# A change to a kernel

A Trainium2 kernel in raw Bass for eight cores. Each change is traced through the code before it is run; then its result is given, and at the end why.

## The inputs

From the reference program:

~~~python
kernel_name = 'mk_decoder_preln_d2_seqx_r8_15be74'
~~~

The reference program's inputs, by name, type and shape, before any split over the cores:

~~~text
x: float32 [4, 256, 256]
ctx_1024: float32 [4, 256, 128]
L0_attn_w_q: float32 [256, 256]
L0_attn_w_k: float32 [256, 256]
L0_attn_w_v: float32 [256, 256]
L0_attn_w_o: float32 [256, 256]
L0_xattn_in_proj_w: float32 [256, 128]
L0_xattn_conv_w: float32 [256, 1, 4]
L0_xattn_conv_b: float32 [256]
L0_xattn_x_proj_w: float32 [40, 256]
L0_xattn_dt_proj_w: float32 [256, 8]
L0_xattn_dt_proj_b: float32 [256]
L0_xattn_A_log: float32 [256, 16]
L0_xattn_D: float32 [256]
L0_ffn_c_fc: float32 [256, 1024]
L0_ffn_c_proj: float32 [256, 1024]
L1_attn_key: float32 [2, 256, 256]
L1_attn_value: float32 [2, 256, 256]
L1_attn_Wqkv: float32 [768, 256]
L1_attn_Wproj: float32 [256, 256]
L1_attn_bproj: float32 [256]
L1_xattn_Wq: float32 [256, 2048]
L1_xattn_Wk: float32 [128, 2048]
L1_xattn_Wv: float32 [128, 2048]
L1_xattn_Wo: float32 [2048, 256]
L1_xattn_gq: float32 [128]
L1_xattn_gk: float32 [128]
L1_ffn_wg: float32 [32, 256]
L1_ffn_w1: float32 [32, 256, 96]
L1_ffn_v1: float32 [32, 256, 96]
L1_ffn_w2: float32 [32, 96, 256]
~~~

## The kernel

This version passes the check below. Parts that the changes do not touch are left out, as marked.

~~~python
from contextlib import ExitStack
import concourse.bass as bass
from concourse import mybir
F32 = mybir.dt.float32
BF16 = mybir.dt.bfloat16
I32 = mybir.dt.int32
F32R = mybir.dt.float32r
ALU = mybir.AluOpType
ACT = mybir.ActivationFunctionType
AX = mybir.AxisListType
P = 128
B, S, D = 4, 256, 256
T = B * S // P
KD = D // P
TOK = B * S
CD = 128
H, HD = 16, 16
NS, DR, TAPS = 16, 8, 4
CSEG = S + TAPS - 1
F = 1024
KF = F // P
NCORES = 8
OH = H // B
OW = OH * HD
WAC = 3 * OW
XH, XD = 16, 128
XW = XH * XD
E, EF, TOPK = 32, 96, 8
GE = 4
NG = E // GE
GW = GE * EF
GT = GW // P
EPS = 1e-5
SBANKS = (0, 1)
DECAY_BANKS = (3, 6)
PAIRS = P // (2 * HD)
WO_BANKS = (4, 5, 0, 1)
GATED_BANKS = (0, 1, 4, 5)
CONTEXT_BANKS = ((6, 7), (2, 3))
KT_BANKS = (4, 5, 4, 5, 2, 3, 2, 3)
XN_BANKS = {2: (0, 1, 6, 7), 3: (0, 1, 2, 3)}
MAGIC = 1.5 * 2.0 ** 23
ROOT_BITS = 0x5F1FFFF9
ROOT_STEP1, ROOT_PART = 2.38924456, 0.703952253
ROOT_STEP2 = (10 / (3 * ROOT_PART ** 2), 5 / ROOT_PART ** 4)
ROOT_FACTOR = ROOT_PART ** 5 * 3 / 8
NEG = -1e30
CPC = TAPS + 3 + NS
CREDIT = 4
class Own:
    def __init__(self, eng, sem):
        self.eng, self.sem, self.n = eng, sem, 0
    def __call__(self, ins):
        ins.then_inc(self.sem, 1)
        self.n += 1
        self.eng.wait_ge(self.sem, self.n)
def decoder(nc, a, out, b_scratch):
    with ExitStack() as ctx:
        def sb(name, shape, dt=F32):
            return ctx.enter_context(nc.sbuf_tensor(name, shape, dt))
        def sem(name):
            return ctx.enter_context(nc.semaphore(name))
        bank = [ctx.enter_context(nc.psum_tensor(f"bank{i}", [P, 512], F32)) for i in range(8)]
        X = sb("X", [P, T, D])
        XN = sb("XN", [P, T, D])
        ATT = XN
        XNT = sb("XNT", [P, KD, TOK])
        XQ = XNT[:, 0, :].bitcast(BF16).rearrange("p (t e) -> p t e", t=T)
        XQT = XNT[:, 1, :].bitcast(BF16).rearrange("p (k n) -> p k n", k=KD)
# ... lines 70 to 74 left out
        own_ = sb("own", [P, 8 + PAIRS])
# ... lines 76 to 81 left out
        QK = sb("QK", [P, 2, KD, TOK])
        QT, KT = QK[:, 0], QK[:, 1]
        ATTN = sb("ATTN", [P, 4224])
        V = ATTN[:, 0:2176].rearrange("p (t h d) -> p t h d", t=T, h=H)
        SBC = ATTN[:, 3200:4224]
        PR = sb("PR", [P, 2, 2, S])
        PT = sb("PT", [P, 2, 2, 2, P])
# ... lines 89 to 94 left out
        sw = sb("sw", [P, 6])
# ... lines 96 to 100 left out
        CTXP = sb("CTXP", [P, B * CSEG])
        CTX = CTXP.rearrange("p (b l) -> p b l", b=B)
        CF = sb("CF", [P, KD, F])
        CPT = sb("CPT", [P, KF, D], BF16)
        pch_xpw = sb("pch_xpw", [P, KD, CPC + DR + 3 * 2 * NS])
        pch, xpw = pch_xpw[:, :, 0:CPC], pch_xpw[:, :, CPC:]
        WA = sb("WA", [P, KD, WAC])
        WP = sb("WP", [P, KD, D])
# ... lines 109 to 112 left out
        UD = sb("UD", [P, 2, KD, TOK])
        U, DT = UD[:, 0], UD[:, 1]
        DTU = sb("DTU", [P, KD, TOK])
        Y = sb("Y", [P, KD, TOK])
        A2 = sb("A2", [P, KD, NS])
        xn_rows = XN[:].rearrange("p t e -> p (t e)")
        XR, BCF = xn_rows[0:3 * 2 * NS + DR, 0:TOK], xn_rows[0:3 * 2 * NS, TOK:]
# ... lines 120 to 123 left out
        QS = CPT[:].rearrange("p k n -> p (k n)").bitcast(F32)[:, 0:B * P].rearrange("p (b q) -> p b q", b=B)
        ATO = sb("ATO", [P, B * OH, HD])
        XO = sb("XO", [P, D])
        XNO = sb("XNO", [P, D])
        XT = sb("XT", [P, KD, P])
        rdo = sb("rdo", [P, B * OH])
        VV = ATTN[:, 0:2 * XW].rearrange("p (t n) -> p t n", t=2)
        WKV = QK[:].rearrange("p a k n -> p (a k n)").rearrange("p (w n) -> p w n", w=2)
        KTC = QK[:].rearrange("p a k n -> p (a k n)").rearrange("p (h s) -> p h s", h=XH)
        WO = UD[:].rearrange("p a k n -> p (a k n)").rearrange("p (h n) -> p h n", h=XH)
        QTC = sb("QTC", [P, XH, P])
        q_words = QTC[:].rearrange("p h q -> p (h q)")
        QO = X[:].rearrange("p t e -> p (t e)").rearrange("p (h b q) -> p h b q", h=OH, b=B)
        KRAW = [q_words, Y[:].rearrange("p k n -> p (k n)")]
        sqj = sb("sqj", [P, 2, 512])
        OT = sb("OT", [P, 2, 2, P])
        SG = QTC[:].rearrange("p h q -> p (h q)")[:, 0:2 * GW].rearrange("p (s n) -> p s n", s=2)
        HE = PR[:].rearrange("p a j s -> p (a j s)")[:, 0:2 * GW].rearrange("p (s n) -> p s n", s=2)
# ... lines 142 to 146 left out
        GL, GS, GR = sb("GL", [P, E]), sb("GS", [P, E]), sb("GR", [P, E])
        gw, gm, top8 = sb("gw", [P, E]), sb("gm", [P, 2]), sb("top8", [P, TOPK])
        turn = ExitStack()
        def shared(name, shape, dt=F32):
            return turn.enter_context(nc.sbuf_tensor(name, shape, dt))
        SEL = shared("SEL", [P, NS, P], BF16)
        shared("SEL_rest", [P, NS, P], BF16)
        QTO = shared("QTO", [P, KD, TOK])
        CP = shared("CP", [P, KF, D])
        da_mem = shared("da_mem", [P, KD * TOK])
        scan_mem = shared("scan_mem", [P, KD * TOK])
        PROD = shared("PROD", [P, 2, 2 * KD, S])
        BCH = shared("BCH", [96, TOK], BF16)
        BC = shared("BC", [P, TOK], BF16)
# ... lines 161 to 165 left out
        DBU = [x.rearrange("p (k n) -> p k n", k=KD) for x in (scan_mem[:, 0:TOK], q_words[:, 0:TOK])]
        ST = scan_mem[:, TOK:2 * TOK].rearrange("p (k n) -> p k n", k=KD)
        BROWS = (q_words[:, TOK:2 * TOK], da_mem[:, 0:TOK], da_mem[:, TOK:2 * TOK])
        KM = sqj[:].rearrange("p a n -> p (a n)").rearrange("p (v n) -> p v n", v=PAIRS)
        DECAY = [bank[i] for i in DECAY_BANKS]
# ... lines 171 to 173 left out
        TAPW, TAPT = taps[:, 0], taps[:, 1]
# ... lines 175 to 177 left out
        CFR = shared("CFR", [P, KD, F], F32R)
        WA2 = [shared(f"WA2_{j}", [P, KD, WAC], F32R) for j in range(2)]
        shared("DA_rest", [P, KD * TOK - 2 * KD * WAC])
        WQ = shared("WQ", [P, KD, XW])
        turn.close()
        ctx.enter_context(turn)
        GWORDS = 2 * KD * GW
        WEA = shared("WEA", [P, 4, GWORDS])
        W2A = shared("W2A", [P, 2048])
        WE = [WEA[:, g, :] for g in range(4)]
# ... lines 188 to 190 left out
        WE = [w.rearrange("p (w k n) -> p w k n", w=2, k=KD) for w in WE]
# ... lines 192 to 202 left out
        def ev(name):
            if name not in names:
                names[name] = sem(name)
            return names[name]
        RL = U.rearrange("p k n -> p (k n)").rearrange("p (s f) -> p s f", s=2)
        SQ = DT.rearrange("p k n -> p (k n)").rearrange("p (s f) -> p s f", s=2)
        QZ = DTU[:, 0, :].bitcast(BF16).rearrange("p (s f) -> p s f", s=2)
        HT = DTU[:, 1, :].bitcast(BF16).rearrange("p (s k n) -> p s k n", s=2, k=KF)
        @block.sync
        def _(sp):
            def get(name, dst):
                sp.dma_start(dst, a[name]).then_inc(load[name], 16)
            get("inw", inw[:])
            get("pch_xpw", pch_xpw[:])
# ... lines 217 to 264 left out
        def _(pool):
            own = Own(pool, own_p)
            pool.sem_inc(ev("y_acc"), CREDIT)
            def const(ins):
                ins.then_inc(consts, 1)
# ... lines 270 to 295 left out
            pool.memset(dtw[0:3 * 2 * NS, :], 0.0).then_inc(ev("sel"), 1)
            pool.wait_ge(ev("scales"), 1)
            for j in range(4):
                pool.tensor_scalar(T2f[:, j * KD * D:(j + 1) * KD * D], W0f[:, j * KD * D:(j + 1) * KD * D],
                                   sw[:, j:j + 1], MAGIC, ALU.mult, ALU.add).then_inc(ev("w0_scaled"), 1)
            pool.wait_ge(ev("xq"), 1)
            for t in range(T):
# ... lines 303 to 306 left out
            for j in range(4):
                pool.tensor_scalar(W0T[:, j].rearrange("p k o -> p (k o)"), T2f[:, j * KD * D:(j + 1) * KD * D], -MAGIC,
                                   1.0, ALU.add, ALU.mult).then_inc(ev("w0t"), 1)
            pool.wait_ge(load["own"], whole["own"])
# ... lines 311 to 317 left out
                pool.wait_ge(ev("sbc"), c + 1)
                for k in range(KD):
                    pool.wait_ge(ev("k_raw"), 2 * c + k + 1)
                    pool.tensor_tensor(KT[:, k, cs], KT[:, k, cs], SBC[:, cs], ALU.mult).then_inc(ev("k_out"), 1)
            def scan_inputs(m):
                n, half = m // 2, slice(m % 2 * 512, m % 2 * 512 + 512)
                pool.wait_ge(ev("b_row%d" % (n % len(BROWS))), 16 * (n // len(BROWS) + 1))
                if m >= 2:
                    pool.wait_ge(ev("scan"), CREDIT + 2 * (m - 2) + KD)
                pool.tensor_tensor(DBU[m % 2], DTU[:, :, half],
                                   BROWS[n % len(BROWS)][:, half].unsqueeze(1).broadcast_to([P, KD, 512]), ALU.mult
                                   ).then_inc(ev("dbu"), 1)
            def sum_states(m):
                pool.wait_ge(ev("cm"), CREDIT + m + 1)
                pool.wait_ge(ev("y_acc"), CREDIT + m)
                ys = Y[:, :, m % 2 * 512:m % 2 * 512 + 512]
                pool.tensor_tensor(ys, ys, PROD[:, m % 2].rearrange("p (k b) l -> p k (b l)", k=KD), ALU.add
                                   ).then_inc(ev("y_acc"), 1)
            pool.wait_ge(ev("dt_sum"), KD)
            half = slice(TOK // 2, TOK)
            pool.tensor_tensor(DTU[:, 0, half], DT[:, 0, half], U[:, 0, half], ALU.mult).then_inc(ev("dt_ready"), 1)
            pool.wait_ge(ev("dt_ready"), 2)
            scan_inputs(0)
            scan_inputs(1)
            for k in range(KD):
                own(pool.tensor_scalar(Y[:, k, :], U[:, k, :], pch[:, k, TAPS + 1:TAPS + 2], 1.0, ALU.mult, ALU.mult))
            for m in range(2 * NS):
                if m + 2 < 2 * NS:
                    scan_inputs(m + 2)
                sum_states(m)
            pool.wait_ge(ev("scales"), 2)
            for raw, dst, j in ((CP, CPT, 5), (CF, CFR, 4)):
                if j == 4:
                    pool.wait_ge(ev("ffn_w"), 1)
                own(pool.tensor_scalar(raw[:], raw[:], sw[:, j:j + 1], MAGIC, ALU.mult, ALU.add))
                own(pool.tensor_scalar(raw[:], raw[:], MAGIC + 1, MAGIC - 1, ALU.min, ALU.max))
                pool.tensor_scalar(dst[:], raw[:], -MAGIC, 1.0, ALU.add, ALU.mult).then_inc(ev("ffn_w"), 1)
            for i in range(T):
                pool.wait_ge(ev("sq_round"), i + 1)
                pool.tensor_scalar(co2[:, i:i + 1], rm[:, i:i + 1], 1.0 / 255.0, swi[:, 5:6], ALU.mult, ALU.mult)
                if i >= 2:
                    pool.wait_ge(ev("qz_t"), i - 1)
                pool.tensor_scalar(QZ[:, i % 2, :], SQ[:, i % 2, :], -MAGIC, 1.0, ALU.add, ALU.mult
                                   ).then_inc(ev("qz"), 1)
                pool.wait_ge(ev("rk"), 1)
                t, q = i // 4, i % 4
                keys = KRAW[t][:, q * 512:q * 512 + 512].rearrange("p (h d) -> p h d", h=4)
                norms = rk[:, t * XH + 4 * q:t * XH + 4 * q + 4].unsqueeze(2).broadcast_to([P, 4, XD])
                pool.tensor_tensor(keys, keys, norms, ALU.mult).then_inc(ev("kn"), 1)
                if i == 5:
                    pool.wait_ge(ev("w_hi"), 1)
                    pool.tensor_tensor(WA2[1][:], WA[:], WA2[0][:].bitcast(F32), ALU.subtract).then_inc(ev("w_lo"), 1)
        @block.scalar
        def _(act):
            for name in ("exp0", "pt0"):
                act.sem_inc(ev(name), CREDIT)
            for k in range(KD):
                act.wait_ge(ev("tap_t"), k + 1)
                act.activation(TAPT[:, k].rearrange("p j n -> p (j n)"), bank[k][:], ACT.Copy).then_inc(ev("tapt"), 1)
            act.wait_ge(load["w0"], whole["w0"])
            for j in range(4):
                act.activation(U.rearrange("p k n -> p (k n)")[:, j * KD * D:(j + 1) * KD * D],
                               W0f[:, j * KD * D:(j + 1) * KD * D],
                               ACT.Abs, accum_out=absW[:, j:j + 1]).then_inc(ev("abs_w"), 1)
            act.wait_ge(ev("abs_w"), 4)
            act.wait_ge(load["cf"], whole["cf"])
            act.activation(U.rearrange("p k n -> p (k n)"), CF[:].rearrange("p k n -> p (k n)"), ACT.Abs,
                           accum_out=absW[:, 4:5]).then_inc(ev("abs_w"), 1)
            act.wait_ge(ev("abs_w"), 5)
            act.wait_ge(load["cp"], whole["cp"])
            act.activation(U.rearrange("p k n -> p (k n)"), CP[:].rearrange("p k n -> p (k n)"), ACT.Abs,
                           accum_out=absW[:, 5:6]).then_inc(ev("abs_w"), 1)
            act.wait_ge(ev("abs_w"), 6)
            for c in range(2):
                for k in range(KD):
                    act.wait_ge(ev("conv_mm"), 2 * c + k + 1)
                    act.activation(U[:, k, c * 512:c * 512 + 512], bank[4 + 2 * c + k][:], ACT.Silu,
                                   bias=pch[:, k, TAPS:TAPS + 1]).then_inc(ev("u"), 1)
            def x_rows(c):
                act.wait_ge(ev("xp_mm"), c + 1)
                act.activation(XR[:, c * 512:c * 512 + 512], bank[4 + 2 * c][0:3 * 2 * NS + DR, :], ACT.Copy
                               ).then_inc(ev("xd"), 1)
            def magnitudes(c):
                act.wait_ge(ev("u"), 4)
                for k in range(KD):
                    act.wait_ge(ev("dt_mm"), 2 * c + k + 1)
                    act.activation(T1[:, k, c * 512:c * 512 + 512], bank[5 + 2 * c - k][:], ACT.Abs,
                                   bias=pch[:, k, TAPS + 2:TAPS + 3]).then_inc(ev("dt_abs"), 1)
            act.wait_ge(ev("xq"), T)
            x_rows(0)
            act.wait_ge(ev("xq_t"), 1)
            act.activation(XQT[:, 0, :], bank[0][:].bitcast(BF16), ACT.Copy).then_inc(ev("xqt"), 1)
            x_rows(1)
            magnitudes(0)
            for c in range(2):
                act.wait_ge(ev("sbc_mm"), c + 1)
                act.activation(SBC[:, c * 512:c * 512 + 512], bank[2 + c][:], ACT.Copy).then_inc(ev("sbc"), 1)
            magnitudes(1)
            act.wait_ge(ev("dt_abs"), 4)
            act.wait_ge(ev("w0t"), 4)
            act.activation(T2, T1, ACT.Exp, scale=-1.0).then_inc(ev("dt_exp"), 1)
            act.activation(A2[:], pch[:, :, TAPS + 3:], ACT.Exp).then_inc(ev("a_exp"), 1)
            for i in range(4):
                act.wait_ge(ev("qk_mm0"), 4 + i + 1)
                act.activation(KT[:, i % 2, i // 2 * 512:i // 2 * 512 + 512], bank[i][:], ACT.Copy, scale=swi[:, 1:2]
                               ).then_inc(ev("k_raw"), 1)
            act.wait_ge(ev("dt_exp"), 1)
            for k in range(KD):
                act.activation(T3[:, k, :], T2[:, k, :], ACT.Ln, bias=onesf[:, 0:1]).then_inc(ev("dt_ln"), 1)
            def values_out(i):
                act.wait_ge(ev("v_mm0"), i + 1)
                for j in range(2):
                    t = 2 * i + j
                    ins = act.activation(V[:, t, :, 0:HD], bank[2 + i][:, j * D:(j + 1) * D].rearrange(
                        "p (h d) -> p h d", h=H), ACT.Copy, scale=co[:, t:t + 1])
                ins.then_inc(ev("v_out0"), 1)
            def exponentials(b, u):
                g, nk = H * b + u, 1 + u % 2
                act.wait_ge(ev("mx0"), g + 1)
                act.wait_ge(ev("t_mm0"), CREDIT + g - 1)
                sbank = bank[SBANKS[u % len(SBANKS)]]
                for j in range(2):
                    ins = act.activation(PR[:, u % 2, j, 0:nk * P], sbank[:, j * S:j * S + nk * P], ACT.Exp,
                                         bias=mx[:, u % 4, j:j + 1])
                ins.then_inc(ev("exp0"), 1)
            def probs_out(b, u):
                g, nk = H * b + u, 1 + u % 2
                act.wait_ge(ev("t_mm0"), CREDIT + g + 1)
                act.wait_ge(ev("o_mm0"), CREDIT + g - 1)
                act.activation(PT[:, u % 2, :, 0:nk, :], bank[2][:].rearrange(
                    "p (j k q) -> p j k q", j=2, k=2)[:, :, 0:nk, :], ACT.Copy).then_inc(ev("pt0"), 1)
            def decay(m):
                half = slice(m % 2 * 512, m % 2 * 512 + 512)
                for k in range(KD):
                    act.wait_ge(ev("scan"), CREDIT + 2 * m + k - 1)
                    act.activation(DECAY[k][:].rearrange("p (b l) -> p b l", b=2)[:, :, 1:],
                                   DT[:, k, half].rearrange("p (b l) -> p b l", b=2)[:, :, 1:],
                                   ACT.Exp, scale=A2[:, k, m // 2:m // 2 + 1]).then_inc(ev("da"), 1)
            for i in range(4):
                values_out(i)
            act.wait_ge(ev("v_out0"), 4)
            act.wait_ge(ev("dt_relu"), 4)
            for k in range(KD):
                act.activation(DECAY[k][:].rearrange("p (b l) -> p b l", b=2)[:, :, 0], onesf[:, 0:2], ACT.Copy,
                               scale=0.0)
            def key_rows(n):
                b, hp = n // (H // 2), n % (H // 2)
                if n % (H // 2 * 2) == 0:
                    act.wait_ge(ev("k_out"), 2 + b)
                if n >= PAIRS:
                    act.wait_ge(ev("s_mm0"), CREDIT + 2 * (n - PAIRS) + 2)
                act.activation(KM[:, hp % PAIRS, :], KT[:, hp // PAIRS, b * S:(b + 1) * S], ACT.Copy,
                               scale=own_[:, 8 + hp % PAIRS:9 + hp % PAIRS]).then_inc(ev("km"), 1)
            key_rows(0)
            key_rows(1)
            act.wait_ge(ev("a_neg"), 1)
            act.wait_ge(ev("dt_ready"), 2)
            decay(0)
            for g in range(H * B):
                exponentials(g // H, g % H)
                if g >= 1:
                    probs_out((g - 1) // H, (g - 1) % H)
                if g % 2 == 0 and g // 2 + 2 < H // 2 * B:
                    key_rows(g // 2 + 2)
                if g % 2 == 0 and g:
                    decay(g // 2)
            probs_out(B - 1, H - 1)
            def context(u):
                t, q = u // 4, u % 4
                act.wait_ge(ev("cv_mm"), u + 1)
                act.activation(VV[:, t, q * 512:q * 512 + 512], bank[CONTEXT_BANKS[u % 2][1]][:], ACT.Copy)
                act.activation(KRAW[t][:, q * 512:q * 512 + 512], bank[CONTEXT_BANKS[u % 2][0]][:], ACT.Copy
                               ).then_inc(ev("ck_out"), 1)
                act.wait_ge(ev("ck_out"), u + 1)
                for j in range(4):
                    h = 4 * q + j
                    ins = act.activation(sqj[:, j % 2, j // 2 * XD:(j // 2 + 1) * XD], KRAW[t][:, h * XD:(h + 1) * XD],
                                         ACT.Square, accum_out=ssk[:, t * XH + h:t * XH + h + 1])
                ins.then_inc(ev("ssk"), 1)
                act.wait_ge(ev("ssk"), u + 1)
            act.wait_ge(ev("o_mm0"), CREDIT + 16 * B)
            context(0)
            act.wait_ge(ev("xq_t"), 3)
            act.activation(XQT[:, 0, :], bank[0][:].bitcast(BF16), ACT.Copy).then_inc(ev("xqt"), 1)
            def gates(half):
                if half == 0:
                    act.wait_ge(ev("y_acc"), CREDIT + 32)
                act.wait_ge(ev("ln1"), half + 1)
                for t in range(half * T // 2, (half + 1) * T // 2):
                    act.activation(T2.rearrange("p k n -> p (k n)")[:, t * D:(t + 1) * D], X[:, t, :], ACT.Silu,
                                   scale=ny[:, t:t + 1], bias=nt[:, t:t + 1]).then_inc(ev("sz"), 1)
            context(1)
            gates(0)
            context(2)
            gates(1)
            context(3)
            def high(L, half):
                for n in (2 * half, 2 * half + 1):
                    act.wait_ge(ev("xn_t"), 4 * (L - 2) + n + 1)
                    act.activation(XN2[0][:, n % 2, n // 2 * 512:n // 2 * 512 + 512], bank[XN_BANKS[L][n]][:], ACT.Copy
                                   ).then_inc(ev("xn_hi"), 1)
            act.wait_ge(ev("gated"), B)
            for u in range(4, 7):
                context(u)
            high(2, 0)
            context(7)
            for i in range(T + 2):
                if i == 3:
                    act.wait_ge(load["wa"], whole["wa"])
                    act.activation(WA2[0][:], WA[:], ACT.Copy).then_inc(ev("w_hi"), 1)
                if i < T:
                    act.wait_ge(ev("fc_mm"), i + 1)
                    if i >= 2:
                        act.wait_ge(ev("qz"), i - 1)
                    for c in range(2):
                        ins = act.activation(RL[:, i % 2, c * 512:c * 512 + 512], bank[2 * (i % 2) + c][:], ACT.Relu,
                                             scale=swi[:, 4:5])
                    ins.then_inc(ev("relu"), 1)
                    act.wait_ge(ev("relu"), i + 1)
# ... lines 537 to 539 left out
                if i >= 2:
# ... lines 541 to 544 left out
                    act.activation(HT[:, t % 2].rearrange("p k n -> p (k n)"), bank[4 + t % 2][:].bitcast(BF16),
                                   ACT.Copy).then_inc(ev("ht"), 1)
            act.wait_ge(ev("g2"), 1)
            def cross_keys_out(p):
                act.wait_ge(ev("kt_mm"), p + 1)
                act.activation(KTC[:, 2 * p:2 * p + 2, :].rearrange("p h s -> p (h s)"), bank[KT_BANKS[p]][:], ACT.Copy,
                               scale=g2[:]).then_inc(ev("kt_out"), 1)
            high(3, 0)
            for p in range(XH // 4):
                cross_keys_out(p)
            high(3, 1)
            for c in range(2):
                act.wait_ge(ev("kv_mm3"), c + 1)
                act.activation(KV3[:, c * 512:c * 512 + 512], bank[4 + c][:], ACT.Copy).then_inc(ev("kv_out3"), 1)
            def own_exp(u):
                act.wait_ge(ev("mx3"), u + 1)
                if u >= 2:
                    act.wait_ge(ev("t_mm3"), u - 1)
                for j in range(2):
                    ins = act.activation(PR[:, u % 2, j, :], bank[1 + u % 3][:, j * S:(j + 1) * S], ACT.Exp,
                                         bias=mx[:, u % 4, j:j + 1])
                ins.then_inc(ev("exp3"), 1)
            def own_probs_out(u):
                act.wait_ge(ev("t_mm3"), u + 1)
                if u >= 2:
                    act.wait_ge(ev("o_mm3"), u - 1)
                act.activation(PT[:, u % 2], bank[6 + u % 2][:].rearrange("p (j k q) -> p j k q", j=2, k=2), ACT.Copy
                               ).then_inc(ev("pt3"), 1)
            for u in range(8):
# ... lines 574 to 580 left out
            for c in range(4):
                act.wait_ge(ev("cq_mm"), c + 1)
                act.activation(QTC[:, 4 * c:4 * c + 4, :].rearrange("p h q -> p (h q)"), bank[4 + c][:], ACT.Copy
                               ).then_inc(ev("cq_out"), 1)
                if c >= 2:
                    act.wait_ge(ev("sq_mm"), c - 1)
                act.activation(sqj[:, c % 2, :], bank[4 + c][:], ACT.Square).then_inc(ev("cq_sq"), 1)
            def cross_exp(p):
                act.wait_ge(ev("cross_mx"), p + 1)
                if p >= 2:
                    act.wait_ge(ev("cross_t_mm"), p - 1)
                for j in range(2):
                    h = 2 * p + j
                    ins = act.activation(PR[:, p % 2, j, :], bank[(2, 3, 0)[p % 3]][:, j * S:(j + 1) * S], ACT.Exp,
                                         bias=nb[:, p % 4, j:j + 1], scale=rs[:, h:h + 1], accum_out=den[:, h:h + 1])
                ins.then_inc(ev("cross_exp"), 1)
            def cross_probs_out(p):
                act.wait_ge(ev("cross_t_mm"), p + 1)
                if p >= 2:
                    act.wait_ge(ev("cross_o_mm"), p - 1)
                act.activation(PT[:, p % 2], bank[4 + p % 2][:].rearrange("p (j k q) -> p j k q", j=2, k=2), ACT.Copy
                               ).then_inc(ev("cross_pt"), 1)
            def cross_heads_out(p):
                act.wait_ge(ev("cross_o_mm"), p + 1)
                if p >= 2:
                    act.wait_ge(ev("cross_y_mm"), p - 1)
                act.activation(OT[:, p % 2].rearrange("p j q -> p (j q)"), bank[6 + p % 2][:, 0:2 * P], ACT.Copy
                               ).then_inc(ev("cross_ot"), 1)
# ... lines 609 to 617 left out
            def silu(g):
                act.wait_ge(ev("moe_gu_mm"), g + 1)
                if g >= 2:
                    act.wait_ge(ev("moe_h"), g - 1)
                act.activation(SG[:, g % 2, :], bank[2 + 2 * (g % 2)][:, 0:GW], ACT.Silu).then_inc(ev("moe_sg"), 1)
            def hidden_out(g):
                act.wait_ge(ev("moe_t_mm"), g + 1)
                if g >= 2:
                    act.wait_ge(ev("moe_y_mm"), g - 1)
                act.activation(HT3[:, g % 2, :], bank[6 + g % 2][:, 0:GW], ACT.Copy).then_inc(ev("moe_ht"), 1)
            for g in range(NG + 1):
                if g < NG:
# ... lines 630 to 633 left out
        def _(dve):
            own = Own(dve, own_v)
            def inverse_root(src, mul, add, out_scale, v, y, t, i):
                c = (ROOT_FACTOR * out_scale) ** -2
                own(dve.tensor_scalar(v, src, mul * c, add * c, ALU.mult, ALU.add))
                own(dve.tensor_scalar(i, v.bitcast(I32), 1, None, ALU.arith_shift_right))
                own(dve.tensor_scalar(y.bitcast(I32), i, -1.0, float(ROOT_BITS), ALU.mult, ALU.add))
                own(dve.tensor_tensor(t, y, y, ALU.mult))
                own(dve.scalar_tensor_tensor(t, t, -1.0, v, ALU.mult, ALU.mult))
                own(dve.scalar_tensor_tensor(y, t, ROOT_STEP1, y, ALU.add, ALU.mult))
                own(dve.tensor_tensor(t, y, y, ALU.mult))
                own(dve.scalar_tensor_tensor(t, t, -1.0, v, ALU.mult, ALU.mult))
                own(dve.scalar_tensor_tensor(t, t, ROOT_STEP2[0], t, ALU.add, ALU.mult))
                return dve.scalar_tensor_tensor(y, t, ROOT_STEP2[1], y, ALU.add, ALU.mult)
            def sums(tiles):
                for t in tiles:
                    ins = dve.bn_stats(stats[:, t, :], X[:, t, :])
                own(ins)
                for t in tiles:
                    ins = dve.bn_aggr(mv[:, t, :], stats[:, t, :])
                own(ins)
            def deviations(tiles):
                ts = slice(tiles[0], tiles[-1] + 1)
                own(inverse_root(mv[:, ts, 1], 1.0, EPS, 1.0, nv[:, ts], ny[:, ts], nt[:, ts], ni[:, ts]))
            def normalise(event, tiles):
                for t in tiles:
                    dve.tensor_scalar(XN[:, t, :], X[:, t, :], mv[:, t, 0:1], ny[:, t:t + 1], ALU.subtract, ALU.mult
                                      ).then_inc(ev(event), 1)
            halves = (range(T // 2), range(T // 2, T))
            def quantise(src):
                own(dve.tensor_reduce(am[:], src[:], AX.X, ALU.max, apply_absolute_value=True))
                own(dve.tensor_scalar(am[:], am[:], EPS, None, ALU.max))
                own(dve.reciprocal(sx[:], am[:]))
                own(dve.tensor_scalar(sx[:], sx[:], 127.0, None, ALU.mult))
                own(dve.tensor_scalar(si[:], am[:], 1.0 / 127.0, None, ALU.mult))
                for t in range(T):
                    ins = dve.tensor_scalar(src[:, t, :], src[:, t, :], sx[:, t:t + 1], MAGIC, ALU.mult, ALU.add)
                own(ins)
                for t in range(T):
                    dve.tensor_scalar(XQ[:, t, :], src[:, t, :], MAGIC, 127.0, ALU.subtract, ALU.min
                                      ).then_inc(ev("xq"), 1)
            def xqt_high(n):
                dve.wait_ge(ev("xq_t"), n)
                dve.tensor_copy(XQT[:, 1, :], bank[1][:].bitcast(BF16)).then_inc(ev("xqt"), 1)
# ... lines 678 to 684 left out
            own(dve.tensor_scalar(swi[:, 0:4], bank[2][:, 0:4], 1.0 / (D * D), EPS, ALU.mult, ALU.max))
            dve.reciprocal(sw[:, 0:4], swi[:, 0:4]).then_inc(ev("scales"), 1)
            dve.wait_ge(ev("ln0"), T)
            quantise(XN)
# ... lines 689 to 691 left out
            dve.wait_ge(ev("w0_scaled"), 4)
            dve.tensor_scalar(T2f, T2f, MAGIC + 1, MAGIC - 1, ALU.min, ALU.max).then_inc(ev("w0_bound"), 1)
            xqt_high(2)
            def queries(i):
                dve.wait_ge(ev("qk_mm0"), i + 1)
                cs = slice(i // 2 * 512, i // 2 * 512 + 512)
                dve.scalar_tensor_tensor(QT[:, i % 2, cs], bank[i][:], cq[:, 0:1], SBC[:, cs], ALU.mult, ALU.mult
                                         ).then_inc(ev("q_raw"), 1)
            def b_and_c(c):
                cs = slice(c * 512, c * 512 + 512)
                dve.wait_ge(ev("xd"), c + 1)
                own(dve.tensor_copy(BCH[:, cs], XR[0:3 * 2 * NS, cs]))
                own(dve.scalar_tensor_tensor(BCF[:, cs], BCH[:, cs], cpart[:, 0:1], XR[0:3 * 2 * NS, cs],
                                             ALU.mult, ALU.add))
                own(dve.tensor_copy(BCH[:, cs], BCF[:, cs]))
                dve.scalar_tensor_tensor(BC[0:3 * 2 * NS, cs], BCH[:, cs], cpart[:, 1:2], BCF[:, cs], ALU.mult, ALU.add
                                         ).then_inc(ev("bc"), 1)
            def relu(c):
                for k in range(KD):
                    dve.wait_ge(ev("dt_abs"), 2 * c + k + 1)
                    dve.tensor_scalar(DT[:, k, c * 512:c * 512 + 512], bank[5 + 2 * c - k][:],
                                      pch[:, k, TAPS + 2:TAPS + 3], 0.0, ALU.add, ALU.max).then_inc(ev("dt_relu"), 1)
            dve.wait_ge(ev("sel"), 1)
            b_and_c(0)
# ... lines 716 to 740 left out
            def maxima(b, u):
                nk = 1 + u % 2
                sbank = bank[SBANKS[u % len(SBANKS)]]
                dve.wait_ge(ev("s_mm0"), CREDIT + H * b + u + 1)
                dve.tensor_reduce(mx[:, u % 4, :], sbank[:].rearrange("p (j k) -> p j k", j=2)[:, :, 0:nk * P],
                                  AX.X, ALU.max, negate=True).then_inc(ev("mx0"), 1)
            def scan(m):
                dve.wait_ge(ev("dbu"), m + 1)
                dve.wait_ge(ev("cm"), CREDIT + m)
                for k in range(KD):
                    dve.wait_ge(ev("da"), 2 * m + k + 1)
                    dve.tensor_tensor_scan(ST[:, k], DECAY[k][:], DBU[m % 2][:, k], 0.0, ALU.mult, ALU.add
                                           ).then_inc(ev("scan"), 1)
            def read_out(m):
                dve.wait_ge(ev("c_mm"), m + 1)
                dve.wait_ge(ev("scan"), CREDIT + 2 * m + KD)
                dve.wait_ge(ev("y_acc"), CREDIT + m - 1)
                dve.tensor_tensor(
                    PROD[:, m % 2].rearrange("p (k b) l -> p k (b l)", k=KD), ST,
                    bank[7][:].unsqueeze(1).broadcast_to([P, KD, 512]), ALU.mult).then_inc(ev("cm"), 1)
            def attention_out(b, qt):
                dve.wait_ge(ev("o_mm0"), CREDIT + H * b + H - 1 + qt)
                if b == 0:
                    dve.wait_ge(ev("b_saved"), 16)
                o = bank[4 + qt][:, 0:H * (HD + 1)].rearrange("p (h d) -> p h d", h=H)
                own(dve.reciprocal(rden[:, qt], o[:, :, HD]))
                dve.tensor_tensor(ATT[:, 2 * b + qt, :].rearrange("p (h d) -> p h d", h=H), o[:, :, 0:HD],
                                  rden[:, qt].unsqueeze(2).broadcast_to([P, H, HD]), ALU.mult
                                  ).then_inc(ev("on0"), 1)
            def ahead(g):
                if g < H * B:
                    maxima(g // H, g % H)
            ahead(0)
            ahead(1)
            for m in range(2 * NS):
                ahead(2 * m + 2)
                scan(m)
                if m and 2 * m % H == 0:
                    attention_out(2 * m // H - 1, 0)
                ahead(2 * m + 3)
                read_out(m)
                if m and 2 * m % H == 0:
                    attention_out(2 * m // H - 1, 1)
            dve.wait_ge(ev("mean_mm"), 2)
            own(dve.tensor_scalar(swi[:, 4:6], bank[6][:, 4:6], 1.0 / (D * F), EPS, ALU.mult, ALU.max))
            dve.reciprocal(sw[:, 4:6], swi[:, 4:6]).then_inc(ev("scales"), 1)
            attention_out(B - 1, 0)
            attention_out(B - 1, 1)
            dve.wait_ge(ev("on0"), CREDIT + 2 * B)
            quantise(ATT)
            own(dve.tensor_scalar(co[:], si[:], swi[:, 3:4], None, ALU.mult))
            xqt_high(4)
            for tiles in halves:
                for i in range(tiles[0] // 2, tiles[-1] // 2 + 1):
                    dve.wait_ge(ev("wo_mm"), i + 1)
                    for j in range(2):
                        t = 2 * i + j
                        ins = dve.scalar_tensor_tensor(X[:, t, :], bank[WO_BANKS[i]][:, j * D:(j + 1) * D],
                                                       co[:, t:t + 1], X[:, t, :], ALU.mult, ALU.add)
                own(ins)
                sums(tiles)
                deviations(tiles)
                ts = slice(tiles[0], tiles[-1] + 1)
                dve.scalar_tensor_tensor(nt[:, ts], mv[:, ts, 0], -1.0, ny[:, ts], ALU.mult, ALU.mult
                                         ).then_inc(ev("ln1"), 1)
            zs = T2.rearrange("p k n -> p (k n)").rearrange("p (b k l) -> p b k l", b=B, k=KD)
            gt = T1.rearrange("p k n -> p (k n)").rearrange("p (b k l) -> p b k l", b=B, k=KD)
            dve.wait_ge(ev("y_acc"), CREDIT + 32)
            for b in range(B):
                dve.wait_ge(ev("sz"), 2 * b + 2)
                dve.tensor_tensor(gt[:, b], Y[:, :, b * S:(b + 1) * S], zs[:, b], ALU.mult
                                  ).then_inc(ev("gated"), 1)
            def add_gated(batches):
                for b in batches:
                    dve.wait_ge(ev("gated_t"), b + 1)
                    ins = dve.tensor_tensor(X[:, 2 * b:2 * b + 2, :], X[:, 2 * b:2 * b + 2, :],
                                            bank[GATED_BANKS[b]][:].rearrange("p (t e) -> p t e", t=2), ALU.add)
                own(ins)
            def low(L, half):
                for n in (2 * half, 2 * half + 1):
                    part = (slice(None), n % 2, slice(n // 2 * 512, n // 2 * 512 + 512))
                    dve.wait_ge(ev("xn_hi"), 4 * (L - 2) + n + 1)
                    dve.tensor_tensor(XN2[1][part], bank[XN_BANKS[L][n]][:], XN2[0][part].bitcast(F32), ALU.subtract
                                      ).then_inc(ev("xn_lo"), 1)
# ... lines 825 to 832 left out
            normalise("ln", halves[1])
            def root(src, out_scale, n, ready, dst):
                inverse_root(src, 1.0 / XD, EPS, out_scale, src, dst, nwt[:, 0:n], nwi[:, 0:n]).then_inc(ev(ready), 1)
            dve.wait_ge(load["gqk_wg"], whole["gqk_wg"])
            dve.tensor_tensor(g2[:], gqk[:, 0:1], gqk[:, 1:2], ALU.mult).then_inc(ev("g2"), 1)
            dve.wait_ge(ev("ssk"), 8)
            root(ssk[:], 1.0, 2 * XH, "rk", rk[:])
            for i in range(T + 3):
                if i < T:
                    dve.wait_ge(ev("relu"), i + 1)
                    own(dve.tensor_reduce(rm[:, i:i + 1], RL[:, i % 2, :], AX.X, ALU.max))
                    own(dve.tensor_scalar(rm[:, i:i + 1], rm[:, i:i + 1], rm[:, i:i + 1], EPS, ALU.mult, ALU.max))
                    own(dve.reciprocal(rx[:, i:i + 1], rm[:, i:i + 1]))
                    own(dve.tensor_scalar(rx[:, i:i + 1], rx[:, i:i + 1], 255.0, None, ALU.mult))
                    dve.wait_ge(ev("square"), i + 1)
                    dve.tensor_scalar(SQ[:, i % 2, :], SQ[:, i % 2, :], rx[:, i:i + 1], MAGIC, ALU.mult, ALU.add
                                      ).then_inc(ev("sq_round"), 1)
                if i == 0:
# ... lines 851 to 874 left out
            def own_queries(c):
                dve.wait_ge(ev("q_mm3"), c + 1)
                q = bank[6 + c][:].rearrange("p (b h n) -> p b h n", b=2, h=2)
                dst = QS[:, 2 * c:2 * c + 2, :]
                own(dve.tensor_scalar(dst, q[:, :, 0, :], own_[:, 0:1], None, ALU.mult))
                own(dve.scalar_tensor_tensor(dst, q[:, :, 1, :], own_[:, 1:2], dst, ALU.mult, ALU.add))
                for h in range(OH):
                    dve.tensor_scalar(QO[:, h, 2 * c:2 * c + 2], dst, own_[:, 2 + h:3 + h], None, ALU.mult
                                      ).then_inc(ev("q_out3"), 1)
            own_queries(0)
            def own_max(u):
                dve.wait_ge(ev("s_mm3"), u + 1)
                dve.tensor_reduce(mx[:, u % 4, :], bank[1 + u % 3][:].rearrange("p (j k) -> p j k", j=2),
                                  AX.X, ALU.max, negate=True).then_inc(ev("mx3"), 1)
            own_max(0)
            own_queries(1)
# ... lines 891 to 923 left out
            def query_norms(c):
                heads = slice(c * XH // 2, (c + 1) * XH // 2)
                dve.wait_ge(ev("sq_mm"), 2 * c + 2)
                own(dve.tensor_copy(ssq[:, heads], bank[c][:, heads]))
                root(ssq[:, heads], float(XD) ** -0.5, XH // 2, "rs", rs[:, heads])
                dve.wait_ge(ev("rs"), c + 1)
            query_norms(0)
            def cross_max(p):
                dve.wait_ge(ev("cross_s_mm"), p + 1)
                own(dve.tensor_reduce(nb[:, p % 4, :], bank[(2, 3, 0)[p % 3]][:].rearrange("p (j k) -> p j k", j=2),
                                      AX.X, ALU.max, negate=True))
                dve.tensor_tensor(nb[:, p % 4, :], nb[:, p % 4, :], rs[:, 2 * p:2 * p + 2], ALU.mult
                                  ).then_inc(ev("cross_mx"), 1)
            def cross_norm(p):
                dve.wait_ge(ev("cross_exp"), p + 1)
                own(dve.reciprocal(xrd[:, 2 * p:2 * p + 2], den[:, 2 * p:2 * p + 2]))
                for j in range(2):
                    h = 2 * p + j
                    ins = dve.tensor_scalar(PR[:, p % 2, j, :], PR[:, p % 2, j, :], xrd[:, h:h + 1], None, ALU.mult)
                ins.then_inc(ev("cross_pn"), 1)
# ... lines 944 to 977 left out
        def _(pe):
            def mm(o, l, r, start=True, stop=True):
                return pe.matmul(o, l, r, start=start, stop=stop)
            def mm3(o, l, r, start=True, stop=True):
                mm(o, l[0], r[0], start, False)
                mm(o, l[0], r[1], False, False)
                return mm(o, l[1], r[0], False, stop)
# ... lines 985 to 987 left out
            def keep_clock(n, b):
                for _ in range(n):
                    mm(bank[b][:], identb[:], identb[:].unsqueeze(1).broadcast_to([P, 4, P]))
# ... lines 991 to 1009 left out
            def transpose_xq(base):
                for k in range(KD):
                    for t in range(T):
                        if k == 0:
                            pe.wait_ge(ev("xq"), base + t + 1)
                        ins = pe.transpose(bank[k][:].bitcast(BF16)[:, t * P:(t + 1) * P],
                                           XQ[:, t, k * P:(k + 1) * P], identb[:])
                    ins.then_inc(ev("xq_t"), 1)
            def x_proj(c):
                pe.wait_ge(ev("u"), 2 * c + 2)
                for k in range(KD):
                    ins = mm(bank[4 + 2 * c][0:3 * 2 * NS + DR, :], xpw[:, k, :], U[:, k, c * 512:c * 512 + 512],
                             k == 0, k == KD - 1)
                ins.then_inc(ev("xp_mm"), 1)
            def dt_proj(c):
                pe.wait_ge(ev("xd"), c + 1)
                for k in range(KD):
                    mm(bank[5 + 2 * c - k][:], dtw[:, k * P:(k + 1) * P], XR[:, c * 512:c * 512 + 512]
                       ).then_inc(ev("dt_mm"), 1)
            def queries_keys(i):
                if i in (2, 3):
                    pe.wait_ge(ev("sbc"), i - 1)
                if i >= 4:
                    pe.wait_ge(ev("q_raw"), i - 3)
                f, c = i % 2, (i // 2) % 2
                for k in range(KD):
                    ins = mm(bank[i % 4][:], W0T[:, i // 4, k, f * P:(f + 1) * P], XQT[:, k, c * 512:c * 512 + 512],
                             k == 0, k == KD - 1)
                ins.then_inc(ev("qk_mm0"), 1)
# ... lines 1039 to 1044 left out
            pe.wait_ge(ev("diag"), 1)
            pe.wait_ge(ev("scales"), 1)
            pe.wait_ge(ev("xqt"), 2)
            for c in range(2):
# ... lines 1049 to 1081 left out
            def transposes(b, u):
                nk = 1 + u % 2
                pe.wait_ge(ev("exp0"), CREDIT + H * b + u + 1)
                pe.wait_ge(ev("pt0"), CREDIT + H * b + u)
                for j in range(2):
                    for k in range(nk):
                        ins = pe.transpose(bank[2][:, (2 * j + k) * P:(2 * j + k + 1) * P],
                                           PR[:, u % 2, j, k * P:(k + 1) * P], identf[:])
                ins.then_inc(ev("t_mm0"), 1)
            def values(b, u):
                hp, qt = u // 2, u % 2
                nk = 1 + qt
                pe.wait_ge(ev("pt0"), CREDIT + H * b + u + 1)
                if hp == 0:
                    pe.wait_ge(ev("on0"), CREDIT + 2 * b - 1 + qt)
                for j in range(2):
                    h = 2 * hp + j
                    for k in range(nk):
                        ins = mm(bank[4 + qt][:, h * (HD + 1):(h + 1) * (HD + 1)], PT[:, u % 2, j, k, :],
                                 V[:, 2 * b + k, h, :], k == 0, k == nk - 1)
                ins.then_inc(ev("o_mm0"), 1)
            def c_rows(m):
                pe.wait_ge(ev("cm"), CREDIT + m)
                mm(bank[7][:], SEL[:, m // 2, :], BC[:, m % 2 * 512:m % 2 * 512 + 512]).then_inc(ev("c_mm"), 1)
# ... lines 1106 to 1126 left out
            def context(u):
                t, q = u // 4, u % 4
                if u == 0:
                    pe.wait_ge(ev("scales"), 2)
                    pe.wait_ge(ev("cm"), CREDIT + 32)
                elif u > 1:
                    pe.wait_ge(ev("ck_out"), u - 1)
                rows = CTX[:, 0, TAPS - 1 + t * P:TAPS - 1 + (t + 1) * P]
                for w in range(2):
                    ins = mm(bank[CONTEXT_BANKS[u % 2][w]][:], rows, WKV[:, w, q * 512:q * 512 + 512])
                ins.then_inc(ev("cv_mm"), 1)
# ... lines 1138 to 1161 left out
            def transpose_xn(L, half):
                for k in range(KD):
                    n = 2 * half + k
                    for t in range(4):
                        if k == 0:
                            pe.wait_ge(ev("ln"), T * (L - 2) + 4 * half + t + 1)
                        ins = pe.transpose(bank[XN_BANKS[L][n]][:, t * P:(t + 1) * P],
                                           XN[:, 4 * half + t, k * P:(k + 1) * P], identf[:])
                    ins.then_inc(ev("xn_t"), 1)
            def split_ready(L, t):
                if t % 4 == 0:
                    pe.wait_ge(ev("xn_lo"), 4 * (L - 2) + 2 * (t // 4 + 1))
# ... lines 1174 to 1178 left out
            keep_clock(8, 6)
            pe.wait_ge(ev("ffn_w"), 2)
            for i in range(T + 3):
                if i < T:
# ... lines 1183 to 1214 left out
            def cross_keys(p):
                if p == 0:
                    pe.wait_ge(ev("kn"), T)
                    pe.wait_ge(ev("ht"), T)
                if p >= 2:
                    pe.wait_ge(ev("kt_out"), p - 1)
                for j in range(2):
                    for t in range(2):
                        h = 2 * p + j
                        ins = pe.transpose(bank[KT_BANKS[p]][:, (2 * j + t) * P:(2 * j + t + 1) * P],
                                           KRAW[t][:, h * XD:(h + 1) * XD], identf[:])
                ins.then_inc(ev("kt_mm"), 1)
# ... lines 1227 to 1240 left out
            def own_scores(u):
                b, r = u // 2, u % 2
                if u % 4 == 0:
                    pe.wait_ge(ev("q_out3"), OH * (u // 4 + 1))
                if u >= 3:
                    pe.wait_ge(ev("exp3"), u - 2)
                for j in range(2):
                    ins = mm(bank[1 + u % 3][:, j * S:(j + 1) * S], QO[:, 2 * r + j, b, :], KV3[:, b * S:(b + 1) * S])
                ins.then_inc(ev("s_mm3"), 1)
            def own_transposes(u):
                pe.wait_ge(ev("exp3"), u + 1)
                if u == 1:
                    pe.wait_ge(ev("q_out3"), 2 * OH)
                if u >= 2:
                    pe.wait_ge(ev("pt3"), u - 1)
                for j in range(2):
                    for k in range(2):
                        ins = pe.transpose(bank[6 + u % 2][:, (2 * j + k) * P:(2 * j + k + 1) * P],
                                           PR[:, u % 2, j, k * P:(k + 1) * P], identf[:])
                ins.then_inc(ev("t_mm3"), 1)
            def own_values(u):
                b, r = u // 2, u % 2
                pe.wait_ge(ev("pt3"), u + 1)
                for j in range(2):
                    h = OH * b + 2 * r + j
                    for k in range(2):
                        ins = mm(bank[4][:, h * (HD + 1):(h + 1) * (HD + 1)], PT[:, u % 2, j, k, :],
                                 V3[:, 2 * b + k, 2 * r + j, :], k == 0, k == 1)
                ins.then_inc(ev("o_mm3"), 1)
# ... lines 1270 to 1297 left out
            def own_transpose(n, xt_bank):
                pe.wait_ge(ev("ln_own"), n)
                for k in range(KD):
                    ins = pe.transpose(xt_bank[:, k * P:(k + 1) * P], XNO[:, k * P:(k + 1) * P], identf[:])
                ins.then_inc(ev("xo_t"), 1)
                pe.wait_ge(ev("xt"), n + 1)
# ... lines 1304 to 1306 left out
            def cross_queries(c):
                for j in range(4):
                    h = 4 * c + j
                    for k in range(KD):
                        ins = mm(bank[4 + c][:, j * P:(j + 1) * P], WQ[:, k, h * XD:(h + 1) * XD], XT[:, k, :],
                                 k == 0, k == KD - 1)
                ins.then_inc(ev("cq_mm"), 1)
            def query_squares(c):
                pe.wait_ge(ev("cq_sq"), c + 1)
                for j in range(4):
                    h = 4 * c + j
                    ins = mm(bank[c // 2][:, h:h + 1], sqj[:, c % 2, j * P:(j + 1) * P], onesf[:, 0:1])
                ins.then_inc(ev("sq_mm"), 1)
            def cross_scores(p):
                if p == 2:
                    pe.wait_ge(ev("rs"), 1)
                if p >= 3:
                    pe.wait_ge(ev("cross_exp"), p - 2)
                for j in range(2):
                    h = 2 * p + j
                    ins = mm(bank[(2, 3, 0)[p % 3]][:, j * S:(j + 1) * S], QTC[:, h, :], KTC[:, h, :])
                ins.then_inc(ev("cross_s_mm"), 1)
            def cross_transposes(p):
                pe.wait_ge(ev("cross_pn"), p + 1)
                if p >= 2:
                    pe.wait_ge(ev("cross_pt"), p - 1)
                for j in range(2):
                    for k in range(2):
                        ins = pe.transpose(bank[4 + p % 2][:, (2 * j + k) * P:(2 * j + k + 1) * P],
                                           PR[:, p % 2, j, k * P:(k + 1) * P], identf[:])
                ins.then_inc(ev("cross_t_mm"), 1)
            def cross_heads(p):
                pe.wait_ge(ev("cross_pt"), p + 1)
                if p >= 2:
                    pe.wait_ge(ev("cross_ot"), p - 1)
                for j in range(2):
                    h = 2 * p + j
                    for k in range(2):
                        ins = mm(bank[6 + p % 2][:, j * P:(j + 1) * P], VV[:, k, h * XD:(h + 1) * XD],
                                 PT[:, p % 2, j, k, :], k == 0, k == 1)
                ins.then_inc(ev("cross_o_mm"), 1)
            def cross_out(p):
                pe.wait_ge(ev("cross_ot"), p + 1)
                if p == 0:
                    pe.wait_ge(ev("rs"), 2)
                for j in range(2):
                    h = 2 * p + j
                    ins = mm(bank[1][:, 0:D], OT[:, p % 2, j, :], WO[:, h, :], h == 0, h == XH - 1)
                ins.then_inc(ev("cross_y_mm"), 1)
# ... lines 1356 to 1384 left out
            def gate_up(g):
                pe.wait_ge(load["we%d" % g], whole["we%d" % g])
                if g >= 2:
                    pe.wait_ge(ev("moe_h"), g - 1)
                for w in range(2):
                    for k in range(KD):
                        ins = mm(bank[2 + 2 * (g % 2) + w][:, 0:GW], XT[:, k, :], WE[g][:, w, k, :], k == 0, k == KD - 1)
                ins.then_inc(ev("moe_gu_mm"), 1)
            def hidden_transposes(g):
                pe.wait_ge(ev("moe_h"), g + 1)
                if g >= 2:
                    pe.wait_ge(ev("moe_ht"), g - 1)
                for j in range(GT):
                    ins = pe.transpose(bank[6 + g % 2][:, j * P:(j + 1) * P], HE[:, g % 2, j * P:(j + 1) * P], identf[:])
                ins.then_inc(ev("moe_t_mm"), 1)
            def down(g):
                pe.wait_ge(ev("moe_ht"), g + 1)
                for j in range(GT):
                    i = GT * g + j
                    if i % 8 == 0:
                        pe.wait_ge(load["w2_%d" % (i // 8)], whole["w2_%d" % (i // 8)])
                    ins = mm(bank[0][:, 0:D], HT3[:, g % 2, j * P:(j + 1) * P], W2[i // 8][:, i % 8, :],
                             i == 0, i == GT * NG - 1)
                ins.then_inc(ev("moe_y_mm"), 1)
# ... lines 1409 to 1417 left out
def kernel(**inputs):
# ... lines 1419 to 1422 left out
    def rows(w, tiles):
        return w.reshape(tiles, P, -1).transpose(1, 0, 2)
# ... lines 1425 to 1453 left out
    for core in range(NCORES):
# ... lines 1455 to 1457 left out
        own = np.zeros((P, 8), np.float32)
# ... lines 1459 to 1472 left out
    aps = {n: nc.dram_tensor(n + "_dram", x.shape, mybir.dt.from_np(x.dtype), kind="ExternalInput").ap()
           for n, x in cores[0].items()}
    out = nc.dram_tensor("out_dram", (P, D), F32, kind="ExternalOutput").ap()
    b_scratch = nc.dram_tensor("b_scratch", (NS, TOK), F32, kind="Internal").ap()
# ... lines 1477 to 1481 left out
~~~

## The check

Each version is built for the chip and then run in the instruction-level simulator with its race detector on. The run must end, and the outputs must be finite and agree with the reference within bounds. A version can fail by a data race, a semaphore race, a deadlock, NaN or inf, wrong values, a read of memory that it has not written, or a refusal by the build. The simulator fills memory that was never written with NaN and refuses most reads of bytes that still belong to an earlier tile. The race detector takes semaphore waits and drains, with what follows from them, as order. Queue order serves between TensorE's matmuls and transposes, except in the row-tile case below; on another engine it does not order a compute instruction's write after an earlier compute instruction's read, whatever the distance. It also counts as data races, when nothing orders them, two engines on one PSUM bank and 32-partition quadrant, reads included; two matmuls from different row tiles of one tiling mode into one bank and quadrant; and two Pool instructions in which different Q7 cores both read or both write the same 16 partitions, the cores being counted from each operand's start partition. A wait on an engine's compute instruction covers its earlier compute instructions. Most reads of SBUF or PSUM bytes last written under another tensor's name are refused, padding included.

## Change 1, to the kernel above

~~~diff
--- before.py
+++ after.py
@@ -345,13 +345,6 @@
                 if m + 2 < 2 * NS:
                     scan_inputs(m + 2)
                 sum_states(m)
-            pool.wait_ge(ev("scales"), 2)
-            for raw, dst, j in ((CP, CPT, 5), (CF, CFR, 4)):
-                if j == 4:
-                    pool.wait_ge(ev("ffn_w"), 1)
-                own(pool.tensor_scalar(raw[:], raw[:], sw[:, j:j + 1], MAGIC, ALU.mult, ALU.add))
-                own(pool.tensor_scalar(raw[:], raw[:], MAGIC + 1, MAGIC - 1, ALU.min, ALU.max))
-                pool.tensor_scalar(dst[:], raw[:], -MAGIC, 1.0, ALU.add, ALU.mult).then_inc(ev("ffn_w"), 1)
             for i in range(T):
                 pool.wait_ge(ev("sq_round"), i + 1)
                 pool.tensor_scalar(co2[:, i:i + 1], rm[:, i:i + 1], 1.0 / 255.0, swi[:, 5:6], ALU.mult, ALU.mult)
@@ -495,10 +488,16 @@
                                          ACT.Square, accum_out=ssk[:, t * XH + h:t * XH + h + 1])
                 ins.then_inc(ev("ssk"), 1)
                 act.wait_ge(ev("ssk"), u + 1)
+            act.wait_ge(ev("scales"), 2)
+            for raw, j in ((CF, 4), (CP, 5)):
+                act.activation(raw[:], raw[:], ACT.Copy, scale=sw[:, j:j + 1], bias=MAGIC).then_inc(ev("ffn_scaled"), 1)
             act.wait_ge(ev("o_mm0"), CREDIT + 16 * B)
             context(0)
             act.wait_ge(ev("xq_t"), 3)
             act.activation(XQT[:, 0, :], bank[0][:].bitcast(BF16), ACT.Copy).then_inc(ev("xqt"), 1)
+            for n, (raw, dst) in enumerate(((CF, CFR), (CP, CPT))):
+                act.wait_ge(ev("ffn_bound"), n + 1)
+                act.activation(dst[:], raw[:], ACT.Copy, bias=-MAGIC).then_inc(ev("ffn_w"), 1)
             def gates(half):
                 if half == 0:
                     act.wait_ge(ev("y_acc"), CREDIT + 32)
@@ -790,6 +789,9 @@
             quantise(ATT)
             own(dve.tensor_scalar(co[:], si[:], swi[:, 3:4], None, ALU.mult))
             xqt_high(4)
+            for n, raw in enumerate((CF, CP)):
+                dve.wait_ge(ev("ffn_scaled"), n + 1)
+                dve.tensor_scalar(raw[:], raw[:], MAGIC + 1, MAGIC - 1, ALU.min, ALU.max).then_inc(ev("ffn_bound"), 1)
             for tiles in halves:
                 for i in range(tiles[0] // 2, tiles[-1] // 2 + 1):
                     dve.wait_ge(ev("wo_mm"), i + 1)
~~~

### Trace

1. The diff, in order.
- Pool loses the `scales >= 2` wait, six tensor_scalars over CP/CPT and CF/CFR, the inner `ffn_w >= 1` wait, and two `ffn_w` increments.
- ACT gains `wait scales >= 2`, two in-place Copies with scale `sw[:, j:j+1]` and bias MAGIC on CF then CP, and two `ffn_scaled` increments.
- ACT gains, after its XQT copy, waits on `ffn_bound` 1 and 2, and copies CF->CFR and CP->CPT with two `ffn_w` increments.
- DVE gains, after `xqt_high(4)`, waits on `ffn_scaled` 1 and 2, and in-place min/max on CF and CP with two `ffn_bound` increments.

2. Do the counts still meet? ACT raises `ffn_scaled` 0->1 (CF), 1->2 (CP). DVE waits 1, 2 and raises `ffn_bound` 1, 2. ACT waits 1, 2 and raises `ffn_w` 1 (CFR) and 2 (CPT). The printed PE consumer is `pe.wait_ge(ev("ffn_w"), 2)`, which covers both results. Each semaphore has one incrementing engine. The meaning of `ffn_w` = 1 has changed from "CPT done" to "CFR done". That matters only to a consumer waiting for exactly 1; the one printed was Pool's own, and it is removed.

3. Can ACT's wait for `scales` 2 close a cycle? It stands after `probs_out(B - 1, H - 1)`. DVE raises the second `scales` after m = 31 and `mean_mm` 2. `scan(31)` needs `da` 64; ACT issues `decay(31)` at g = 62, before the new wait. The last maxima feed exponentials already issued. PE's `context(0)` itself waits `scales` 2 before raising `cv_mm`, and ACT already needed `cv_mm` 1 in its next call. So the second `scales` could never have depended on ACT work after that point. No cycle.

4. Can the later pair of waits deadlock? DVE reaches the clamps after `attention_out(3, ...)`, `quantise(ATT)` and `xq_t` 4. ACT before its wait has issued all pt0 copies, `context(0)` and the third `xqt` increment. `transpose_xq` waits only for `xq`, which DVE raises without ACT. PE `context(1)` has no wait and `context(2)` needs `ck_out` 1, already given by `context(0)`. DVE waits for `ffn_scaled`, issued by ACT before `context(0)`. The exact PE call order here is left out, but none of the printed bodies up to `xq_t` 4 needs an ACT event behind the new wait.

5. In-place ordering on CF and CP. Earlier reads are ACT's Abs passes, and `act.wait_ge(ev("abs_w"), 6)` follows them, so the new write is ordered after those reads. The DVE clamp follows the ACT write through `ffn_scaled`; the ACT subtraction follows the clamp through `ffn_bound`. For CP the same chain holds with value 2. ACT's read of `sw[:, 4:6]` follows DVE's reciprocal by `scales` 2. All are ordered by semaphore.

6. CFR reuses first-turn bytes: KD x F x 4 = 8192 B per partition, equal to SEL 4096 + SEL_rest 4096, if it begins at the turn's base (lines around it are left out). Is PE still reading SEL? `c_rows(31)` raises `c_mm` 32, and DVE's `read_out(31)` waits for it, long before `ffn_bound` 1. ACT then writes CFR. Formerly Pool gained the same fact through `cm`. PROD is a separate question: Pool's `sum_states(31)` may not be ordered before `ffn_bound`, since DVE's `read_out(31)` waits only y_acc CREDIT + 30. On the printed sizes PROD lies far above, after SEL, SEL_rest, QTO, CP, da_mem and scan_mem, so CFR does not touch it.

7. CPT: 8 x 256 x 2 = 4096 B, viewed later as QS. `own_queries` writes QS in layer 3, after feed-forward work behind `ffn_w` 2 and later events. PE reads CPT only after `ffn_w` 2. A CPT write now comes later than before, with ACT and DVE ordering behind it. Both names match their reads; CFR is written whole under CFR and CPT whole under CPT.

8. WQ is 16384 B and by sizes would cover CP (8192) and da_mem (8192). Its DMA wait is in the left-out SP lines. If that wait were `ffn_w` 1, it would now release CP while the ACT read is still to come. The waits with value 2 remain correct. The printed lines do not show which it is; this is residual risk and no finding.

9. What did Pool's removed waits protect? The remaining loop begins with `sq_round` 1. It reads `swi[:, 5:6]`, written by DVE before the second `scales`, and DVE is ordered before `sq_round`. QZ overwrites DTU, last read by Pool in `scan_inputs(31)`; queue order alone would not cover this write after a read. DVE waited `dbu` 32 in `scan(31)`, and `sq_round` brings that back to Pool. Keys in Y (KRAW[1]) follow Pool's `y_acc` CREDIT + 32 through DVE's gated products and `rk`. For these accesses of the remaining loop, the removed own() waits are replaced by these chains.

10. Operand legality. ACT Copy already takes a [P, 1] scale here (`scale=swi[:, 1:2]`). The new float bias with Copy is an immediate; the Trainium skill page "ScalarE: Activation LUTs" says scale and bias are immediates or per-partition pointers, applied as one fused multiply-add. ACT writing F32R already occurs for WA2[0], and ACT writing BF16 for XQT. Shapes agree: CF and CFR [P, 2, 1024]; CP and CPT [P, 8, 256]. DVE takes one SBUF source with immediates. No PSUM operand is added.

11. Values. Before: round(w * s) and then + MAGIC, two operations; now one fused rounding. Near MAGIC = 1.5 * 2^23 the spacing is 1, so the result is MAGIC plus the nearest integer, differing only if the extra product rounding had crossed a half. Clamp gives MAGIC - 1, MAGIC or MAGIC + 1; subtracting MAGIC gives exactly -1, 0 or 1, representable in BF16 and F32R. Copy evaluates identity, whose budget is 1 ULP on the table page; the kernel's passing form already stores exact BF16 integers through Copy (XQT). One ULP at MAGIC would be a whole step, so this relies on Copy being exact, which an identity cubic in an exact offset supports. No large shift is expected.

12. Space: no tensor is added, only two semaphores, `ffn_scaled` and `ffn_bound`. The printed names stay below the 256 on the core, of which some are reserved.

13. Weighing: nothing printed fails. The riskiest new access is ACT's write of CFR over SEL, closed by `dve.wait_ge(ev("c_mm"), m + 1)` ahead of `ffn_bound`. The swapped meaning of `ffn_w` = 1 for an unseen DMA over CP is the main remaining doubt; a race there would be the failure. The forecast is a pass.

Verdict before the run: it passes the check (chance of passing: 72 in 100).

### Result

The version failed with a data race.

~~~text
RaceCondition: Single-core race (core 0)
WRITE(CFR) without proper synchronization with prior op WRITE(CP) which is DVE instruction #290, but this WRITE is only synchronized with DVE instructions through #289.
Prior Instruction I-2262 : DVE TensorScalarPtr wait:S[ffn_scaled]>=2 out=[dt.float32@CP_set:[[2048, 128], [1, 2048]]] in=[dt.float32@CP_set:[[2048, 128], [1, 2048]], 12582913, 12582911] op0=AluOpType.min reverse0=False op1=AluOpType.max reverse1=False apply_transpose=False is_tensor_scalar_addr=False is_scalar_tensor_tensor=False is_tensor_tensor_scan=False negate_second_output=False  update:S[ffn_bound]++1
Current Instruction I-1223 : ACT Activation wait:S[ffn_bound]>=1 out=[dt.float32r@CFR_set:[[2048, 128], [1, 2048]]] in=[dt.float32@CF_set:[[2048, 128], [1, 2048]], -12582912, 1, 0] func=ActivationFunctionType.Copy  update:S[ffn_w]++1
~~~

## Trying a fix

The message names ACT's copy CF->CFR, which waits for `ffn_bound` 1, and DVE's in-place clamp of CP, which raises `ffn_bound` to 2. So CFR shares bytes with CP, and step 6 of the trace put CFR at the wrong base. The loop `for n, (raw, dst) in enumerate(((CF, CFR), (CP, CPT))):` set this off: it writes CFR while CP is being clamped, and would read CP for CPT only afterwards. The removed Pool loop took CP first and waited for `ffn_w` 1 before CF. While CFR shares these bytes, a repair has to finish both the clamp and the CPT read before CFR is written. Waiting for `ffn_bound` 2 alone would leave CP overwritten before it is read. All three stages therefore take CP first, and ACT waits for `ffn_w` 1 before CFR, since its queue does not order a write after a read.

~~~diff
--- before.py
+++ after.py
@@ -490,5 +490,5 @@
                 act.wait_ge(ev("ssk"), u + 1)
             act.wait_ge(ev("scales"), 2)
-            for raw, j in ((CF, 4), (CP, 5)):
+            for raw, j in ((CP, 5), (CF, 4)):
                 act.activation(raw[:], raw[:], ACT.Copy, scale=sw[:, j:j + 1], bias=MAGIC).then_inc(ev("ffn_scaled"), 1)
             act.wait_ge(ev("o_mm0"), CREDIT + 16 * B)
@@ -496,6 +496,8 @@
             act.wait_ge(ev("xq_t"), 3)
             act.activation(XQT[:, 0, :], bank[0][:].bitcast(BF16), ACT.Copy).then_inc(ev("xqt"), 1)
-            for n, (raw, dst) in enumerate(((CF, CFR), (CP, CPT))):
+            for n, (raw, dst) in enumerate(((CP, CPT), (CF, CFR))):
                 act.wait_ge(ev("ffn_bound"), n + 1)
+                if n:
+                    act.wait_ge(ev("ffn_w"), n)
                 act.activation(dst[:], raw[:], ACT.Copy, bias=-MAGIC).then_inc(ev("ffn_w"), 1)
             def gates(half):
@@ -790,5 +792,5 @@
             own(dve.tensor_scalar(co[:], si[:], swi[:, 3:4], None, ALU.mult))
             xqt_high(4)
-            for n, raw in enumerate((CF, CP)):
+            for n, raw in enumerate((CP, CF)):
                 dve.wait_ge(ev("ffn_scaled"), n + 1)
                 dve.tensor_scalar(raw[:], raw[:], MAGIC + 1, MAGIC - 1, ALU.min, ALU.max).then_inc(ev("ffn_bound"), 1)
~~~

CFR is now written after `ffn_bound` 2, which covers both clamps, and after `ffn_w` 1, which covers the read of CP. The new wait is met by ACT's own preceding copy, so it closes no cycle, and `ffn_w` 1 again means that CPT is done. The remaining risk is a left-out consumer of `ffn_w`, such as a load, that relied on Pool having finished `sum_states(31)`; ACT's increment does not by itself carry that. A pass is more likely. Chance of passing: 80 in 100.

The patched version passed the check.

The run confirms that taking CP first, with both waits, clears the reported race and shows no second fault in the simulator; the patched version was not run on a chip. The patch cures the fault and keeps the work on ACT and DVE. It gives up only CF-first order. The shared bytes forbid that order in the last stage, the write of CFR; the scaling and the clamps could keep it if the waits matched. The forecast's left-out consumer of `ffn_w` was a guess, and no race there was reported. No hunk was tested alone.

## Why change 1 failed

Where two tensors share bytes, every use of the old one must end before the new one is written. A wait or a drain, with what follows from it, must carry that order across engines and, on any engine but TensorE, also for a compute instruction's write after an earlier compute instruction's read in the same queue. This comes from the check's rules. Before the change, Pool's trip order and its inner wait protected these bytes.

A chip would be harmed as well: the ScalarE queue is strict FIFO by the Trainium skill's PSUM page, so in the failing version the CFR write goes ahead of the CP read, and the down-projection weights are lost.

The trace in hindsight. Step 6 is where it went wrong. It assumed that CFR lies over SEL and SEL_rest "if it begins at the turn's base", because 4096 + 4096 = 8192. CP is 8192 B as well, and that candidate was not tried.

The printed sizes point to it. Two WA2 tensors of 1536 B and `shared("DA_rest", [P, KD * TOK - 2 * KD * WAC])` of 5120 B total 8192 B, exactly `da_mem`. So CFR, allocated just before WA2, likely stands where CP stands, just before `da_mem`; the message then shows the overlap.

Step 2 noted the changed meaning of `ffn_w` 1 and dismissed it. Step 9, which asked what Pool's removed waits protected, dealt with the own() waits and left out the one under `if j == 4:`.

Step 7's "Both names match their reads" holds for CFR and CPT but leaves out CP, whose bytes ACT would read after writing them under the name CFR. Step 5 likewise orders only the accesses made under the names CF and CP. Step 8 puts WQ (16384 B) over CP and `da_mem`; by these sizes it likely lies over `scan_mem` and PROD. Step 13 named SEL as the riskiest ground under CFR.

To carry over. When a removed loop fixed an order and held a wait between its trips, find which bytes that wait protected, matching shared-memory tensors by allocation order and size, before letting the new loops run in another order.
